# A change to a kernel

A Trainium2 kernel in raw Bass. Each change is traced through the code before it is run; then its result is given, and at the end why.

## The inputs

The reference program's inputs, by name, type and shape:

~~~text
L0_attn_x: float32 [4, 1024, 128]
L0_attn_w_in: float32 [128, 128]
L0_attn_log_lambda: float32 [128]
L0_attn_w_out: float32 [128, 128]
L0_attn_D_skip: float32 [128]
L0_attn_ln1_g: float32 [128]
L0_attn_ln1_b: float32 [128]
L0_attn_ln2_g: float32 [128]
L0_attn_ln2_b: float32 [128]
L0_attn_w1: float32 [256, 128]
L0_attn_b1: float32 [256]
L0_attn_w2: float32 [128, 256]
L0_attn_b2: float32 [128]
L0_ffn_router_w: float32 [128, 64]
L0_ffn_shared_gate_w: float32 [128, 64]
L0_ffn_shared_up_w: float32 [128, 64]
L0_ffn_shared_down_w: float32 [64, 128]
L0_ffn_expert_gate_k: float32 [64, 128, 64]
L0_ffn_expert_up_k: float32 [64, 128, 64]
L0_ffn_expert_down_k: float32 [64, 64, 128]
L1_ffn_router_w: float32 [32, 128]
L1_ffn_router_bias: float32 [32]
L1_ffn_gate_w: float32 [32, 128, 128]
L1_ffn_up_w: float32 [32, 128, 128]
L1_ffn_down_w: float32 [32, 128, 128]
L1_ffn_sgate_w: float32 [512, 128]
L1_ffn_sup_w: float32 [512, 128]
L1_ffn_sdown_w: float32 [128, 512]
~~~

## The kernel

This version passes the check below. Parts that the changes do not touch are left out, as marked.

~~~python
import concourse.bass as bass
from concourse import mybir
from contextlib import ExitStack
P = 128
SEQS, T, D = 4, 1024, 128
CH = 512
NT = CH // P
HALVES = T // CH
CHUNKS = SEQS * HALVES
TILES = SEQS * T // P
E0, I0 = 64, 64
E1 = 32
# ... lines 13 to 16 left out
HEADS, HD = 16, 8
HG = HEADS // 4
VW = HD + 1
# ... lines 20 to 27 left out
M_BANK, Y_BANK = 4, 5
A_BANK, B_BANK, O_BANK = 6, 7, 7
# ... lines 30 to 32 left out
V0_STEPS = HALVES * (PRE0_STEPS + 1) + 1
V1_STEPS = HALVES * (PRE1_STEPS + 1 + HG)
STEPS = [[(g, k) for g in range(HG) for k in range(NT * (half + 1))] for half in range(HALVES)]
STEP0 = [0, len(STEPS[0])]
ALL_STEPS = len(STEPS[0]) + len(STEPS[1])
# ... lines 38 to 53 left out
class Beside:
    def __init__(self, parts=iter(())):
        self.parts = parts
        self.due = next(parts, None)
    def after(self, unit):
        while self.due is not None and self.due <= unit:
            self.due = next(self.parts, None)
def two_layers(nc, x, weights0, weights1, small, vectors, bias1, constants, x1, out):
    F, R, I = mybir.dt.float32, mybir.dt.float32r, mybir.dt.int32
    ALU, ACT, AX = mybir.AluOpType, mybir.ActivationFunctionType, mybir.AxisListType
    ctx = ExitStack()
    with ctx:
# ... lines 66 to 70 left out
        x_res = sb("x_res", [P, NT, D])
        w_hi = sb("w_hi", [P, U1, 3, P], R)
        w_lo = sb("w_lo", [P, U1, 3, P], R)
# ... lines 74 to 76 left out
        h_hi = sb("h_hi", [P, 2, CH], R)
        h_lo = sb("h_lo", [P, 2, CH], R)
# ... lines 79 to 96 left out
        rows = sb("rows", [P, NT, D])
        g_t = sb("g_t", [P, CH])
        heads_out = sel_raw = g_t
        s_rows = sb("s_rows", [P, 2, NT, D])
# ... lines 101 to 120 left out
        ps = ctx.enter_context(nc.psum_tensor("ps", [P, 8, 512], F))
        s_small, s_xln, s_xres = sem("s_small"), sem("s_xln"), sem("s_xres")
        s_stage = [sem(f"s_stage{i}") for i in range(RING)]
        s_store = [sem("s_store0"), sem("s_store1")]
# ... lines 125 to 131 left out
        L = [{n: sem(f"{n}{i}") for n in names} for i in range(2)]
        unit = "pe_g pe_u pe_m gate_act gate_done prod_done hid_done hhi_done hlo_done pe_down".split()
        N = [{n: sem(f"{n}{i}") for n in unit} for i in range(2)]
# ... lines 135 to 138 left out
        logit_done, score_exp, val_done, y_tanh = map(sem, "logit_done score_exp val_done y_tanh".split())
        pe_stack, q_done, k_done = sem("pe_stack"), sem("q_done"), sem("k_done")
        pe_s, exp_done, causal_done = sem("pe_s"), sem("exp_done"), sem("causal_done")
        pe_pv, o_done, pe_ot, so_done = sem("pe_pv"), sem("o_done"), sem("pe_ot"), sem("so_done")
        def nth(b, half, per_chunk, k):
            return b * (HALVES * per_chunk) + (half * per_chunk + k)
# ... lines 145 to 148 left out
        def causal_after(half, s):
            before = 2 * sum(diagonal(0, k) for _, k in STEPS[0]) * half
            return before + 2 * sum(diagonal(half, k) for _, k in STEPS[half][:s + 1])
        ALL_CAUSAL = causal_after(1, len(STEPS[1]) - 1)
        def last_of_group(half, s):
            return 0 <= s < len(STEPS[half]) and STEPS[half][s][1] == NT * (half + 1) - 1
        UNITS, MASKED, ORDER = (U0, U1), (M0, M1), ((ORDER0, ORDER0), ORDER1)
        def slot(layer, half, t):
            return (half * UNITS[layer] + t) % 2
# ... lines 158 to 160 left out
            return r, 16 * (t // RING + 1) if not layer else 16 * ((t + U0) // RING + 1)
        block = ctx.enter_context(nc.Block())
        @block.sync
# ... lines 164 to 170 stand in the diff
                    if t >= RING:
                        sp.wait_ge(wlo_done[layer], t - RING + 1)
                    elif layer:
                        sp.wait_ge(wlo_done[0], U0 - RING + t + 1)
                    r, _ = staged(layer, t)
                    sp.dma_start(stage[:, r, :], src[t, :, :]).then_inc(s_stage[r], 16)
# ... lines 177 to 211 stand in the diff
            nc.scalar.activation(lam[:, 0:1], vec[:, V_LL:V_LL + 1], ACT.Exp, scale=-1.0).then_inc(setup_act, 1)
            nc.scalar.activation(sel[:, :, :].rearrange("p a b -> p (a b)"), sel_raw[:, :], ACT.Copy).then_inc(setup_act, 1)
            nc.scalar.activation(onehot1[:, :], cst[0:2 * E1, C_OH1:C_OH1 + E1], ACT.Copy).then_inc(setup_act, 1)
            def split_hi(layer, t):
                r, count = staged(layer, t)
                act.wait_ge(s_stage[r], count)
                if layer and t < U0:
                    act.wait_ge(N[0]["pe_down"], nth(SEQS - 1, 1, U0, t + 1))
                nc.scalar.activation(w_hi[:, t, :, :].rearrange("p a b -> p (a b)"), stage[:, r, :],
                                     ACT.Copy).then_inc(whi_done[layer], 1)
            def normalise(src, dst, done):
                for t in range(NT):
                    last = nc.scalar.activation(dst[:, t, :], src[:, t, :], ACT.Identity, bias=shift[:, t:t + 1],
                                                scale=rstd[:, 1, t:t + 1])
                last.then_inc(done, 1)
            def prelude0(b, half):
                c = L[0]
                def at(k, per=1):
                    return nth(b, half, per, k)
                yield 3
                act.wait_ge(c["norm_done"], at(1, 3))
                normalise(x_ln, xn, c["xn_done"])
                yield 6
                act.wait_ge(c["pe_xt"], at(1))
                nc.scalar.activation(x_hi[:, half, :], ps[:, A_BANK, :], ACT.Copy).then_inc(c["xhi_done"], 1)
                yield 8
                act.wait_ge(c["norm_done"], at(2, 3))
                normalise(xn, rows, u0_done)
                yield 9
                act.wait_ge(c["pe_logits"], at(1))
                nc.scalar.activation(aff[:, :, :].rearrange("p t e -> p (t e)"), ps[:, A_BANK, 0:NT * E0], ACT.Exp,
                                     scale=-1.0).then_inc(aff_exp, 1)
                yield 10
                act.wait_ge(pe_ut, at(1))
                nc.scalar.activation(u_t, ps[:, B_BANK, :], ACT.Identity, bias=vec[:, V_B1:V_B1 + 1],
                                     scale=vec[:, V_G1:V_G1 + 1]).then_inc(u_done, 1)
                yield 12
                act.wait_ge(pe_up, at(1))
                nc.scalar.activation(v_t, ps[:, A_BANK, :], ACT.Copy, scale=lam[:, 2:3]).then_inc(v_done, 1)
                yield 20
                act.wait_ge(c["norm_done"], at(3, 3))
                normalise(x2, rows, h0_done)
                yield 22
                act.wait_ge(pe_ht, at(1))
                nc.scalar.activation(v_t, ps[:, B_BANK, :], ACT.Identity, bias=vec[:, V_B2:V_B2 + 1],
                                     scale=vec[:, V_G2:V_G2 + 1]).then_inc(h_done, 1)
                yield 23
                act.wait_ge(c["pe_mask"], at(1))
                nc.scalar.activation(mask_t[:, half, :], ps[:, A_BANK, :], ACT.Copy).then_inc(c["mask_done"], 1)
                yield 25
                for i, bank in enumerate((A_BANK, B_BANK)):
                    act.wait_ge(pe_f, at(i + 1, 2))
                    nc.scalar.activation(relu[:, i, :], ps[:, bank, :], ACT.Relu,
                                         bias=vec[:, V_FB + i:V_FB + i + 1]).then_inc(relu_done, 1)
                yield 27
                act.wait_ge(pe_z2, at(1))
                nc.scalar.activation(z_t, ps[:, A_BANK, :], ACT.Identity, bias=vec[:, V_B:V_B + 1]).then_inc(z2_done, 1)
            def prelude1(b, half):
                c = L[1]
                def at(k, per=1):
                    return nth(b, half, per, k)
                yield 6
                act.wait_ge(c["norm_done"], at(1))
                normalise(x_ln, xn, c["xn_done"])
                yield 8
                act.wait_ge(c["pe_xt"], at(1))
                nc.scalar.activation(x_hi[:, half, :], ps[:, A_BANK, :], ACT.Copy).then_inc(c["xhi_done"], 1)
                yield 15
                act.wait_ge(logit_done, at(1))
                nc.scalar.activation(aff[:, :, 0:E1], aff[:, :, 0:E1], ACT.Exp).then_inc(score_exp, 1)
# ... lines 282 to 297 stand in the diff
                        nc.scalar.activation(g_t[:, :], ps[:, Y_BANK, :], ACT.Tanh, scale=0.5).then_inc(y_tanh, 1)
                for kind, t in ORDER[layer][half]:
# ... lines 300 to 315 stand in the diff
                            split_hi(1, t - 3)
                    elif kind == "stack":
                        act.wait_ge(pe_stack, nth(b, half, HG, t + 1))
                        nc.scalar.activation(q_stack[:, t, :], ps[:, 2 * pair_of(layer, half, kind, t), :],
                                             ACT.Copy).then_inc(q_done, 1)
                    elif t < len(STEPS[half]):
# ... lines 322 to 351 stand in the diff
            def link(ins):
                ins.then_inc(v_step, 1)
                state["n"] += 1
                dve.wait_ge(v_step, state["b"] + state["n"])
            def link_alone(ins):
                link(ins)
                dve.sem_inc(waited_dve, 1)
            def norm(src, done, first, second, third):
                yield first
                for t in range(NT):
                    last = nc.vector.bn_stats(stats[:, t, :], src[:, t, :])
                link_alone(last)
                for t in range(NT):
                    last = nc.vector.bn_aggr(mv[:, t, :], stats[:, t, :])
                link(last)
                link(nc.vector.tensor_scalar(var[:, :], mv[:, :, 1], LN_EPS, None, ALU.add))
                yield second
                link(nc.vector.tensor_scalar(rstd[:, 0, :].bitcast(I), var[:, :].bitcast(I), -0.5, 1597463007.0,
                                             ALU.mult, ALU.add))
                for i in range(3):
                    y, y2 = rstd[:, i % 2, :], rstd[:, (i + 1) % 2, :]
                    link(nc.vector.tensor_tensor(newton[:, :], y, y, ALU.mult))
                    if i == 1:
                        yield third
                    link(nc.vector.scalar_tensor_tensor(out=newton[:, :], in0=newton[:, :], scalar=-0.5, in1=var[:, :],
                                                        op0=ALU.mult, op1=ALU.mult))
                    link(nc.vector.scalar_tensor_tensor(out=y2, in0=newton[:, :], scalar=1.5, in1=y,
                                                        op0=ALU.add, op1=ALU.mult))
                nc.vector.scalar_tensor_tensor(out=shift[:, :], in0=mv[:, :, 0], scalar=-1.0, in1=rstd[:, 1, :],
                                               op0=ALU.mult, op1=ALU.mult).then_inc(done, 1)
# ... lines 382 to 391 left out
            def prelude0(b, half):
# ... lines 393 to 395 left out
                def ln2():
                    yield 4
                    dve.wait_ge(c["xn_done"], at(1))
# ... lines 399 to 419 left out
                for t in range(NT):
                    last = nc.vector.max(top8[:, t, :], aff[:, t, :])
# ... lines 422 to 426 left out
                nc.vector.tensor_tensor_scan(y_t, lam[:, 0:1].to_broadcast([P, CH]), v_t,
                                             carry[:, 0:1] if half else 0.0, ALU.mult, ALU.add).then_inc(y_scan, 1)
                yield 13
                for t in range(NT):
                    last = nc.vector.match_replace(picked[:, t, :], top8[:, t, :], aff[:, t, :], -1.0)
# ... lines 432 to 434 left out
                nc.vector.scalar_tensor_tensor(out=z_t, in0=u_t, scalar=vec[:, V_D:V_D + 1], in1=ps[:, B_BANK, :],
                                               op0=ALU.mult, op1=ALU.add).then_inc(z_done, 1)
# ... lines 437 to 449 left out
                nc.vector.tensor_tensor(s_rows[:, half, :, :], x2, bank_rows(B_BANK), ALU.add).then_inc(s_done, 1)
            def prelude1(b, half):
                c = L[1]
                def at(k, per=1):
                    return nth(b, half, per, k)
                yield 3
                dve.wait_ge(s_xln, 16 * at(1 + CHUNKS))
                yield from norm(x_ln, c["norm_done"], 3, 4, 5)
                yield 8
                dve.wait_ge(c["xhi_done"], at(1))
                nc.vector.tensor_tensor(x_lo[:, half, :], ps[:, A_BANK, :], x_hi[:, half, :].bitcast(F),
                                        ALU.subtract).then_inc(c["xlo_done"], 1)
                yield 14
                dve.wait_ge(c["pe_logits"], at(1))
                lg = aff[:, :, 0:E1]
                link(nc.vector.tensor_tensor(lg, ps[:, A_BANK, 0:NT * E1].rearrange("p (t e) -> p t e", t=NT),
                                             bias_sb[:, :].unsqueeze(1).to_broadcast([P, NT, E1]), ALU.add))
                link(nc.vector.tensor_reduce(rsum[:, 0, :], lg, AX.X, ALU.max))
                nc.vector.tensor_tensor(lg, lg, spread(rsum[:, 0, :], E1), ALU.subtract).then_inc(logit_done, 1)
                yield 15
                dve.wait_ge(score_exp, at(1))
                link(nc.vector.tensor_reduce(rsum[:, 0, :], lg, AX.X, ALU.add))
                link(nc.vector.reciprocal(rsum[:, 1, :], rsum[:, 0, :]))
                link_alone(nc.vector.tensor_tensor(scores1[:, :, 0:E1], lg, spread(rsum[:, 1, :], E1), ALU.mult))
                yield 16
                for t in range(NT):
                    last = nc.vector.max(top8[:, t, :], scores1[:, t, 0:E1])
                link(last)
                link_alone(nc.vector.memset(top8[:, :, 4:8], -1.0))
                yield 17
                for t in range(NT):
                    last = nc.vector.match_replace(aff[:, t, 0:E1 + 4], top8[:, t, :], scores1[:, t, :], -2.0)
                link(last)
                yield 18
                pk = picked[:, :, 0:E1]
                link(nc.vector.scalar_tensor_tensor(out=pk, in0=aff[:, :, 0:E1], scalar=0.0, in1=scores1[:, :, 0:E1],
                                                    op0=ALU.max, op1=ALU.subtract))
                link(nc.vector.tensor_reduce(rsum[:, 0, :], pk, AX.X, ALU.add))
                link(nc.vector.tensor_scalar(rsum[:, 1, :], rsum[:, 0, :], -1e-12, None, ALU.min))
                yield 19
                mask_rows(pk, E1, c)
            def split_lo(layer, t):
                dve.wait_ge(whi_done[layer], t + 1)
                r, _ = staged(layer, t)
# ... lines 494 to 511 stand in the diff
                    a = slot(layer, half, t)
                    bank = 2 * pair_of(layer, half, "unit", t)
                    g, hd = gate[:, a, :], hid[:, a, :]
                    dve.wait_ge(n["gate_act"], nth(b, half, units, t + 1))
                    if layer:
                        nc.vector.scalar_tensor_tensor(out=g, in0=g, scalar=1.0, in1=ps[:, bank, :], op0=ALU.add,
                                                       op1=ALU.mult).then_inc(n["gate_done"], 1)
                        dve.wait_ge(n["gate_done"], nth(b, half, units, t + 1))
                    dve.wait_ge(n["pe_u"], nth(b, half, units, t + 1))
                    if t < masked:
# ... lines 522 to 535 stand in the diff
                                          xn[:, :, :].rearrange("p t (h c) -> p t h c", c=HD)).then_inc(val_done, 1)
# ... lines 537 to 545 stand in the diff
                            split_lo(1, t - 4)
                    elif kind == "stack":
                        dve.wait_ge(pe_stack, nth(b, half, HG, t + 1))
                        nc.vector.tensor_copy(k_stack[:, t, half * CH:(half + 1) * CH],
                                              ps[:, 2 * pair_of(layer, half, kind, t) + 1, :]).then_inc(k_done, 1)
                    else:
                        if last_of_group(half, t - 1):
                            dve.wait_ge(pe_pv, b * ALL_STEPS + STEP0[half] + t)
                            nc.vector.tensor_copy(heads_out[:, :], ps[:, O_BANK, :]).then_inc(o_done, 1)
                        if last_of_group(half, t - 3):
                            g = STEPS[half][t - 3][0]
                            dve.wait_ge(pe_ot, nth(b, half, HG, g + 1))
                            o = ps[:, A_BANK, :].rearrange("p (t j c) -> p t j c", t=NT, j=4)
                            link(nc.vector.reciprocal(rden[:, :, :], o[:, :, :, HD]))
                            nc.vector.tensor_tensor(
# ... lines 561 to 567 stand in the diff
                beside.after(units)
            dve.wait_ge(s_small, 80)
# ... lines 570 to 576 left out
            dve.wait_ge(setup_act, 1)
            link(nc.vector.tensor_scalar(lam[:, 1:2], lam[:, 0:1], 1.0, None, ALU.add))
# ... lines 579 to 617 stand in the diff
                            pool.wait_ge(exp_done, b * (2 * ALL_STEPS) + 2 * step + p + 1)
                            pool.sem_inc(waited_pool, 1)
                            part = prob[:, step % 2, 2 * p:2 * p + 2, c0:c0 + P]
# ... lines 621 to 637 stand in the diff
            def transposes(bank, src, done):
                for t in range(NT):
                    last = nc.tensor.transpose(ps[:, bank, t * P:(t + 1) * P], src(t), ident)
                last.then_inc(done, 1)
            def split3(dst, w0, w1, m0, m1, start, stop):
                mm(dst, w0, m0, start=start, stop=False)
                mm(dst, w0, m1, start=False, stop=False)
                return mm(dst, w1, m0, start=False, stop=stop)
            def logits(experts, c0, half):
                for t in range(NT):
                    dst = ps[:, A_BANK, t * experts:(t + 1) * experts]
# ... lines 649 to 651 left out
                    for i, (x_, w_) in enumerate(terms):
                        last = mm(dst, x_, w_, start=i == 0, stop=i == 3)
                return last
            a_read = []
            def use_a(reader):
                for waited in a_read:
                    pe.wait_ge(*waited)
                a_read[:] = [reader]
            def prelude0(b, half):
                c = L[0]
                def at(k, per=1):
# ... lines 663 to 672 stand in the diff
                logits(E0, 0, half).then_inc(c["pe_logits"], 1)
                yield 9
                pe.wait_ge(u0_done, at(1))
                transposes(B_BANK, lambda t: rows[:, t, :], pe_ut)
# ... lines 677 to 688 left out
                transposes(B_BANK, lambda t: rows[:, t, :], pe_ht)
# ... lines 690 to 695 left out
                for i, bank in enumerate((A_BANK, B_BANK)):
                    mm(ps[:, bank, :], small_sb[:, S_W1 + i * P:S_W1 + (i + 1) * P], v_t,
# ... lines 698 to 700 left out
                for i in range(2):
                    last = mm(ps[:, A_BANK, :], small_sb[:, S_W2 + i * P:S_W2 + (i + 1) * P], relu[:, i, :],
                              start=i == 0, stop=i == 1)
                last.then_inc(pe_z2, 1)
# ... lines 705 to 707 left out
            def prelude1(b, half):
                c = L[1]
                def at(k, per=1):
                    return nth(b, half, per, k)
                yield 7
                pe.wait_ge(c["xn_done"], at(1))
                use_a((c["xlo_done"], at(1)))
                transposes(A_BANK, lambda t: xn[:, t, :], c["pe_xt"])
                yield 14
                use_a((logit_done, at(1)))
                logits(E1, E0, half).then_inc(c["pe_logits"], 1)
                yield 21
# ... lines 720 to 745 stand in the diff
                    step, c0 = STEP0[half] + s, first_col(half, k)
                    pe.wait_ge(exp_done, b * (2 * ALL_STEPS) + 2 * step + 2)
                    if diagonal(half, k):
                        pe.wait_ge(causal_done, b * ALL_CAUSAL + causal_after(half, s))
                    if k == 0 and g > 0:
                        pe.wait_ge(o_done, nth(b, half, HG, g))
                    for j in range(4):
                        last = mm(ps[32 * j:32 * j + VW, O_BANK, c0:CH], values[:, k, 4 * g + j, :],
# ... lines 754 to 769 stand in the diff
                        else:
# ... lines 771 to 777 stand in the diff
                rest = None
                for kind, t in ORDER[layer][half]:
                    if rest is not None and (kind != "step" or t >= len(STEPS[half])):
# ... lines 781 to 798 stand in the diff
                            last = mm(ps[:, bank + which, :], sel[r, 2 * which + 1, :], xl[r, :], start=False, stop=True)
                        last.then_inc(pe_stack, 1)
                    else:
                        if t < len(STEPS[half]):
                            g, k = STEPS[half][t]
                            step, c0 = STEP0[half] + t, first_col(half, k)
                            if k == 0:
                                pe.wait_ge(q_done, nth(b, half, HG, g + 1))
                                pe.wait_ge(k_done, nth(b, half, HG, g + 1))
                            for p in range(2):
                                if p == 1:
                                    if rest is not None:
                                        rest_of_unit(rest)
# ... lines 812 to 818 stand in the diff
                                              q_stack[r, g, c0:CH], start=True, stop=True)
                                last.then_inc(pe_s, 1)
                        if t == len(STEPS[half]):
                            values_product(t - 1)
                        if last_of_group(half, t - 2):
                            g = STEPS[half][t - 2][0]
                            pe.wait_ge(o_done, nth(b, half, HG, g + 1))
                            use_a((so_done, nth(b, half, HG, g + 1)))
# ... lines 827 to 854 stand in the diff
        i = 0
        for half, order in enumerate(orders):
            for kind, t in order:
                uses = 0 if kind == "step" and t >= len(STEPS[half]) else 2 if kind == "step" else 1
                for p in range(uses):
                    table[layer, half, kind, t, p] = i % 2
# ... lines 861 to 864 left out
def pair_of(layer, half, kind, t, p=0):
    return PAIRS[layer, half, kind, t, p]
def _units(parts, units):
    import numpy as np
    w = np.zeros((units, P, 3, P), np.float32)
# ... lines 870 to 873 left out
    return w.reshape(units, P, 3 * P)
# ... lines 875 to 886 left out
def kernel(**inputs):
# ... lines 888 to 919 left out
    x1 = nc.dram_tensor("x1_dram", (SEQS * T, D), mybir.dt.float32, kind="Internal").ap()
# ... lines 921 to 923 left out
~~~

## The check

Each version is built for the chip and then run in the instruction-level simulator with its race detector on. The run must end, and the outputs must be finite and agree with the reference within bounds. A version can fail by a data race, a semaphore race, a deadlock, NaN or inf, wrong values, a read of memory that it has not written, or a refusal by the build. The simulator fills memory that was never written with NaN and refuses most reads of bytes that still belong to an earlier tile. The race detector takes semaphore waits and drains, with what follows from them, as order. Queue order serves between TensorE's matmuls and transposes, except in the row-tile case below; on another engine it does not order a compute instruction's write after an earlier compute instruction's read, whatever the distance. It also counts as data races, when nothing orders them, two engines on one PSUM bank and 32-partition quadrant, reads included; two matmuls from different row tiles of one tiling mode into one bank and quadrant; and two Pool instructions in which different Q7 cores both read or both write the same 16 partitions, the cores being counted from each operand's start partition. A wait on an engine's compute instruction covers its earlier compute instructions. Most reads of SBUF or PSUM bytes last written under another tensor's name are refused, padding included.

## Change 1, to the kernel above

~~~diff
--- before.py
+++ after.py
@@ -164,7 +164,7 @@
         def _(sp):
             def tiles(dram, b, half):
                 return dram.rearrange("(t p) d -> p t d", p=P)[:, bass.ds(b * (2 * NT) + half * NT, NT), :]
-            def load_ln(src, layer, b, half):
+            def load_ln(src, b, half):
                 sp.dma_start(x_ln[:, :, :], tiles(src, b, half)).then_inc(s_xln, 16)
             def load_units(layer, src):
                 for t in range(UNITS[layer]):
@@ -177,35 +177,39 @@
             def wait_alone(semaphore, count):
                 sp.wait_ge(semaphore, count)
                 sp.sem_inc(waited_sp, 1)
-            def sequence(layer, b, src, dst, load_next, units=None):
-                c = L[layer]
-                wait_alone(c["xn_done"], nth(b, 0, 1, 1))
-                load_ln(src, layer, b, 1)
-                sp.dma_start(x_res[:, :, :], tiles(src, b, 0)).then_inc(s_xres, 16)
-                if load_next is not None:
-                    wait_alone(c["xn_done"], nth(b, 1, 1, 1))
-                    load_next()
-                for half in range(HALVES):
-                    if half:
-                        sp.dma_start(x_res[:, :, :], tiles(src, b, half)).then_inc(s_xres, 16)
-                        if units is not None:
-                            units()
-                    wait_alone(c["x_new"], nth(b, half, 1, 1))
-                    sp.dma_start(tiles(dst, b, half), x_res[:, :, :]).then_inc(s_store[layer], 16)
-                    wait_alone(s_store[layer], 16 * nth(b, half, 1, 1))
+            def load_res(src, b, half):
+                sp.dma_start(x_res[:, :, :], tiles(src, b, half)).then_inc(s_xres, 16)
+            def next_ln(layer, b, half, src, next_b, next_half):
+                wait_alone(L[layer]["xn_done"], nth(b, half, 1, 1))
+                load_ln(src, next_b, next_half)
+            def store(layer, b, half, dst):
+                wait_alone(L[layer]["x_new"], nth(b, half, 1, 1))
+                sp.dma_start(tiles(dst, b, half), x_res[:, :, :]).then_inc(s_store[layer], 16)
+                wait_alone(s_store[layer], 16 * nth(b, half, 1, 1))
+            def rows(layer, src, dst, last_loads, units):
+                load_res(src, 0, 0)
+                next_ln(layer, 0, 0, src, 0, 1)
+                with sp.Fori(0, SEQS - 1) as b:
+                    next_ln(layer, b, 1, src, b + 1, 0)
+                    store(layer, b, 0, dst)
+                    load_res(src, b, 1)
+                    next_ln(layer, b + 1, 0, src, b + 1, 1)
+                    store(layer, b, 1, dst)
+                    load_res(src, b + 1, 0)
+                last_loads()
+                store(layer, SEQS - 1, 0, dst)
+                load_res(src, SEQS - 1, 1)
+                units()
+                store(layer, SEQS - 1, 1, dst)
             sp.dma_start(cst[:, :], constants[:, 0:C_SEL]).then_inc(s_small, 16)
-            load_ln(x, 0, 0, 0)
+            load_ln(x, 0, 0)
             sp.dma_start(vec[:, :], vectors).then_inc(s_small, 16)
             sp.dma_start(sel_raw[:, :], constants[:, C_SEL:C_END]).then_inc(s_small, 16)
             sp.dma_start(small_sb[:, :], small).then_inc(s_small, 16)
             sp.dma_start(bias_sb[:, :], bias1.partition_broadcast(P)).then_inc(s_small, 16)
             load_units(0, weights0)
-            with sp.Fori(0, SEQS - 1) as b:
-                sequence(0, b, x, x1, lambda: load_ln(x, 0, b + 1, 0))
-            sequence(0, SEQS - 1, x, x1, lambda: load_ln(x1, 1, 0, 0), lambda: load_units(1, weights1))
-            with sp.Fori(0, SEQS - 1) as b:
-                sequence(1, b, x1, out, lambda: load_ln(x1, 1, b + 1, 0))
-            sequence(1, SEQS - 1, x1, out, None)
+            rows(0, x, x1, lambda: next_ln(0, SEQS - 1, 1, x1, 0, 0), lambda: load_units(1, weights1))
+            rows(1, x1, out, lambda: None, lambda: None)
         @block.scalar
         def _(act):
             act.wait_ge(s_small, 80)
@@ -282,16 +286,16 @@
                 yield 22
                 act.wait_ge(c["pe_mask"], at(1))
                 nc.scalar.activation(mask_t[0:2 * E1, half, :], ps[0:2 * E1, A_BANK, :], ACT.Copy).then_inc(c["mask_done"], 1)
-            def chunk(layer, b, half, beside, next_weights=False):
+            def chunk(layer, b, half, beside, first=False, last=False, next_weights=False):
                 n, c, units = N[layer], L[layer], UNITS[layer]
-                def hi(half, t):
+                def hi(t):
                     a = slot(layer, half, t)
                     act.wait_ge(n["hid_done"], nth(b, half, units, t + 1))
-                    if half or t >= 2:
+                    if not first or t >= 2:
                         act.wait_ge(n["pe_down"], nth(b, half, units, t - 1))
                     nc.scalar.activation(h_hi[:, a, :], hid[:, a, :], ACT.Copy).then_inc(n["hhi_done"], 1)
-                def experts_out(half):
-                    act.wait_ge(n["pe_down"], nth(b, half, units, units))
+                def experts_out(k):
+                    act.wait_ge(n["pe_down"], nth(b, half, units, k * units))
                     if layer == 0:
                         nc.scalar.activation(g_t[:, :], ps[:, Y_BANK, :], ACT.Silu).then_inc(c["y_done"], 1)
                     else:
@@ -300,16 +304,14 @@
                     if kind == "unit":
                         a = slot(layer, half, t)
                         act.wait_ge(n["pe_g"], nth(b, half, units, t + 1))
-                        if half or t >= 2:
+                        if not first or t >= 2:
                             act.wait_ge(n["hid_done"], nth(b, half, units, t - 1))
                         nc.scalar.activation(gate[:, a, :], ps[:, 2 * pair_of(layer, half, kind, t), :],
                                              ACT.Tanh if layer else ACT.Silu,
                                              scale=0.5 if layer else 1.0).then_inc(n["gate_act"], 1)
-                        if t >= 1:
-                            hi(half, t - 1)
-                        elif half:
-                            hi(0, units - 1)
-                        if half and t == 1:
+                        if not first or t >= 1:
+                            hi(t - 1)
+                        if not first and t == 1:
                             experts_out(0)
                         beside.after(t)
                         if next_weights and t >= 3:
@@ -322,30 +324,30 @@
                         step, c0 = STEP0[half] + t, first_col(half, STEPS[half][t][1])
                         for p in range(2):
                             act.wait_ge(pe_s, b * (2 * ALL_STEPS) + 2 * step + p + 1)
-                            if step >= 2 and p == 0:
+                            if (not first or t >= 2) and p == 0:
                                 act.wait_ge(pe_pv, b * ALL_STEPS + step - 1)
                             bank = 2 * pair_of(layer, half, kind, t, p)
                             nc.scalar.activation(prob[:, step % 2, 2 * p:2 * p + 2, c0:CH], ps[:, bank:bank + 2, c0:CH],
                                                  ACT.Exp, scale=HD ** -0.5).then_inc(exp_done, 1)
-                if half:
-                    hi(1, units - 1)
+                if last:
+                    hi(units - 1)
                     experts_out(1)
                 beside.after(units)
             for t in range(U0):
                 split_hi(0, t)
             Beside(prelude0(0, 0)).after(U0)
+            chunk(0, 0, 0, Beside(prelude0(0, 1)), first=True)
             with act.Fori(0, SEQS - 1) as b:
-                chunk(0, b, 0, Beside(prelude0(b, 1)))
                 chunk(0, b, 1, Beside(prelude0(b + 1, 0)))
-            chunk(0, SEQS - 1, 0, Beside(prelude0(SEQS - 1, 1)))
-            chunk(0, SEQS - 1, 1, Beside(prelude1(0, 0)), next_weights=True)
+                chunk(0, b + 1, 0, Beside(prelude0(b + 1, 1)))
+            chunk(0, SEQS - 1, 1, Beside(prelude1(0, 0)), last=True, next_weights=True)
             for t in range(U0 - 3, U1):
                 split_hi(1, t)
+            chunk(1, 0, 0, Beside(prelude1(0, 1)), first=True)
             with act.Fori(0, SEQS - 1) as b:
-                chunk(1, b, 0, Beside(prelude1(b, 1)))
                 chunk(1, b, 1, Beside(prelude1(b + 1, 0)))
-            chunk(1, SEQS - 1, 0, Beside(prelude1(SEQS - 1, 1)))
-            chunk(1, SEQS - 1, 1, Beside())
+                chunk(1, b + 1, 0, Beside(prelude1(b + 1, 1)))
+            chunk(1, SEQS - 1, 1, Beside(), last=True)
         @block.vector
         def _(dve):
             state = {"n": 0, "b": 0}
@@ -494,18 +496,18 @@
                 nc.vector.tensor_tensor(w_lo[:, t, :, :].rearrange("p a b -> p (a b)"), stage[:, r, :],
                                         w_hi[:, t, :, :].rearrange("p a b -> p (a b)").bitcast(F),
                                         ALU.subtract).then_inc(wlo_done[layer], 1)
-            def chunk(layer, b, half, beside, next_weights=False):
+            def chunk(layer, b, half, beside, first=False, last=False, next_weights=False):
                 n, c, units, masked = N[layer], L[layer], UNITS[layer], MASKED[layer]
-                def experts_out(half):
-                    dve.wait_ge(y_tanh, nth(b, half, 1, 1))
+                def experts_out(k):
+                    dve.wait_ge(y_tanh, nth(b, half, 1, k))
                     nc.vector.scalar_tensor_tensor(out=g_t[:, :], in0=g_t[:, :], scalar=1.0, in1=ps[:, Y_BANK, :],
                                                    op0=ALU.add, op1=ALU.mult).then_inc(c["y_done"], 1)
-                def residual(half):
-                    dve.wait_ge(c["pe_gt"], nth(b, half, 1, 1))
-                    dve.wait_ge(s_xres, 16 * nth(b, half, 1, 1 + layer * CHUNKS))
+                def residual(k):
+                    dve.wait_ge(c["pe_gt"], nth(b, half, 1, k))
+                    dve.wait_ge(s_xres, 16 * nth(b, half, 1, k + layer * CHUNKS))
                     link(nc.vector.scalar_tensor_tensor(
                         out=rows[:, :, :].rearrange("p t d -> p (t d)"),
-                        in0=s_rows[:, half, :, :].rearrange("p t d -> p (t d)"), scalar=0.5 if layer else 1.0,
+                        in0=s_rows[:, half if k else 1 - half, :, :].rearrange("p t d -> p (t d)"), scalar=0.5 if layer else 1.0,
                         in1=ps[:, A_BANK, :], op0=ALU.mult, op1=ALU.mult))
                     nc.vector.tensor_tensor(x_res[:, :, :], x_res[:, :, :], rows[:, :, :], ALU.add).then_inc(c["x_new"], 1)
                 def hidden(t):
@@ -522,14 +524,14 @@
                         nc.vector.tensor_tensor(g, g, ps[:, bank + 1, :], ALU.mult).then_inc(n["prod_done"], 1)
                         dve.wait_ge(n["prod_done"], nth(b, half, masked, t + 1))
                         dve.wait_ge(n["pe_m"], nth(b, half, masked, t + 1))
-                    if half or t >= 2:
+                    if not first or t >= 2:
                         dve.wait_ge(n["hlo_done"], nth(b, half, units, t - 1))
                     other = ps[:, M_BANK if t < masked else bank + 1, :]
                     if layer:
-                        last = nc.vector.scalar_tensor_tensor(out=hd, in0=g, scalar=0.5, in1=other, op0=ALU.mult, op1=ALU.mult)
+                        ins = nc.vector.scalar_tensor_tensor(out=hd, in0=g, scalar=0.5, in1=other, op0=ALU.mult, op1=ALU.mult)
                     else:
-                        last = nc.vector.tensor_tensor(hd, g, other, ALU.mult)
-                    last.then_inc(n["hid_done"], 1)
+                        ins = nc.vector.tensor_tensor(hd, g, other, ALU.mult)
+                    ins.then_inc(n["hid_done"], 1)
                 if layer:
                     dve.wait_ge(c["xn_done"], nth(b, half, 1, 1))
                     nc.vector.tensor_copy(values[:, half * NT:(half + 1) * NT, :, 0:HD],
@@ -537,9 +539,9 @@
                 for kind, t in ORDER[layer][half]:
                     if kind == "unit":
                         hidden(t)
-                        if layer and half and t == 1:
+                        if layer and not first and t == 1:
                             experts_out(0)
-                        if half and t == 3:
+                        if not first and t == 3:
                             residual(0)
                         beside.after(t)
                         if next_weights and t >= 4:
@@ -561,7 +563,7 @@
                                 s_rows[:, half, :, g * 32:(g + 1) * 32].rearrange("p t (j c) -> p t j c", j=4),
                                 o[:, :, :, 0:HD], rden[:, :, :].unsqueeze(3).to_broadcast([P, NT, 4, HD]),
                                 ALU.mult).then_inc(so_done, 1)
-                if half:
+                if last:
                     if layer:
                         experts_out(1)
                     residual(1)
@@ -579,39 +581,37 @@
             link(nc.vector.reciprocal(lam[:, 0:1], lam[:, 1:2]))
             nc.vector.tensor_scalar(lam[:, 2:3], lam[:, 0:1], -1.0, 1.0, ALU.mult, ALU.add).then_inc(setup_dve, 1)
             Beside(prelude0(0, 0)).after(U0)
-            def sequences(layer, per_sequence, pre):
+            def inner(layer, per_sequence, pre):
                 before = state["n"]
                 with dve.Fori(0, SEQS - 1) as b:
                     state.update(n=before, b=b * per_sequence)
-                    chunk(layer, b, 0, Beside(pre(b, 1)))
                     chunk(layer, b, 1, Beside(pre(b + 1, 0)))
+                    chunk(layer, b + 1, 0, Beside(pre(b + 1, 1)))
                 if state["n"] - before != per_sequence:
                     raise ValueError(f"layer {layer}: {state['n'] - before} steps a sequence")
                 state.update(n=before + (SEQS - 1) * per_sequence, b=0)
-            sequences(0, V0_STEPS, prelude0)
-            chunk(0, SEQS - 1, 0, Beside(prelude0(SEQS - 1, 1)))
-            chunk(0, SEQS - 1, 1, Beside(prelude1(0, 0)), next_weights=True)
+            chunk(0, 0, 0, Beside(prelude0(0, 1)), first=True)
+            inner(0, V0_STEPS, prelude0)
+            chunk(0, SEQS - 1, 1, Beside(prelude1(0, 0)), last=True, next_weights=True)
             for t in range(U0 - 4, U1):
                 split_lo(1, t)
-            sequences(1, V1_STEPS, prelude1)
-            chunk(1, SEQS - 1, 0, Beside(prelude1(SEQS - 1, 1)))
-            chunk(1, SEQS - 1, 1, Beside())
+            chunk(1, 0, 0, Beside(prelude1(0, 1)), first=True)
+            inner(1, V1_STEPS, prelude1)
+            chunk(1, SEQS - 1, 1, Beside(), last=True)
         @block.gpsimd
         def _(pool):
-            def chunk(layer, b, half):
+            def chunk(layer, b, half, first=False, last=False):
                 n, units = N[layer], UNITS[layer]
-                def lo(half, t):
+                def lo(t):
                     a = slot(layer, half, t)
                     pool.wait_ge(n["hhi_done"], nth(b, half, units, t + 1))
-                    if half or t >= 2:
+                    if not first or t >= 2:
                         pool.wait_ge(n["pe_down"], nth(b, half, units, t - 1))
                     nc.gpsimd.tensor_tensor(h_lo[:, a, :], hid[:, a, :], h_hi[:, a, :].bitcast(F),
                                             ALU.subtract).then_inc(n["hlo_done"], 1)
                 for kind, t in ORDER[layer][half]:
-                    if kind == "unit" and t >= 1:
-                        lo(half, t - 1)
-                    elif kind == "unit" and half:
-                        lo(0, units - 1)
+                    if kind == "unit" and (not first or t >= 1):
+                        lo(t - 1)
                     elif kind == "step" and t < len(STEPS[half]) and diagonal(half, STEPS[half][t][1]):
                         step, c0 = STEP0[half] + t, first_col(half, STEPS[half][t][1])
                         for p in range(2):
@@ -621,17 +621,19 @@
                             nc.gpsimd.affine_select(out=part, in_=part, compare_op=ALU.is_ge, fill=0.0, base=0,
                                                     pattern=[[0, 2], [1, P]], channel_multiplier=-1)\
                                 .then_inc(causal_done, 1)
-                if half:
-                    lo(1, units - 1)
+                if last:
+                    lo(units - 1)
             for t in range(U0):
                 pool.wait_ge(whi_done[0], t + 1)
                 nc.gpsimd.tensor_tensor(w_lo[:, t, :, :].rearrange("p a b -> p (a b)"), stage[:, t % RING, :],
                                         w_hi[:, t, :, :].rearrange("p a b -> p (a b)").bitcast(F),
                                         ALU.subtract).then_inc(wlo_done[0], 1)
             for layer in range(2):
-                with pool.Fori(0, SEQS) as b:
-                    for half in range(HALVES):
-                        chunk(layer, b, half)
+                chunk(layer, 0, 0, first=True)
+                with pool.Fori(0, SEQS - 1) as b:
+                    chunk(layer, b, 1)
+                    chunk(layer, b + 1, 0)
+                chunk(layer, SEQS - 1, 1, last=True)
         @block.tensor
         def _(pe):
             mm = nc.tensor.matmul
@@ -663,10 +665,9 @@
                     return nth(b, half, per, k)
                 yield 5
                 pe.wait_ge(c["xn_done"], at(1))
-                if not half:
-                    x_new = nth(b, half, 1, -1)
-                    if not isinstance(x_new, int) or x_new > 0:
-                        pe.wait_ge(c["x_new"], x_new)
+                x_new = nth(b, half, 1, -1)
+                if not isinstance(x_new, int) or x_new > 0:
+                    pe.wait_ge(c["x_new"], x_new)
                 transposes(A_BANK, lambda t: xn[:, t, :], c["pe_xt"])
                 yield 8
                 pe.wait_ge(c["xlo_done"], at(1))
@@ -720,26 +721,35 @@
                 pe.wait_ge(c["mask_rows"], at(1))
                 use_a((c["mask_done"], at(1)))
                 transposes(A_BANK, lambda t: msk[:, t, :], c["pe_mask"])
-            released = []
-            def chunk(layer, b, half, beside):
+            def pair_readers(layer, b, half):
+                n = N[layer]
+                for kind, t in ORDER[layer][half]:
+                    if kind == "unit":
+                        yield ((n["prod_done"], nth(b, half, MASKED[layer], t + 1)) if t < MASKED[layer] else
+                               (n["hid_done"], nth(b, half, UNITS[layer], t + 1)),)
+                    elif kind == "stack":
+                        yield (q_done, nth(b, half, HG, t + 1)), (k_done, nth(b, half, HG, t + 1))
+                    elif t < len(STEPS[half]):
+                        for p in range(2):
+                            yield ((exp_done, b * (2 * ALL_STEPS) + 2 * (STEP0[half] + t) + p + 1),)
+            def chunk(layer, b, half, beside, first=False, last=False):
                 n, c, units, masked = N[layer], L[layer], UNITS[layer], MASKED[layer]
-                if not half:
-                    released.clear()
-                def pair(kind, t, p, *readers):
-                    i = len(released)
-                    for waited in released[i - 2] if i >= 2 else ():
+                before = [()] * 2 if first else list(pair_readers(layer, *((b, 0) if half else (b - 1, 1))))[-2:]
+                readers = iter(before + list(pair_readers(layer, b, half)))
+                def pair(kind, t, p=0):
+                    for waited in next(readers):
                         pe.wait_ge(*waited)
-                    released.append(readers)
                     return 2 * pair_of(layer, half, kind, t, p)
-                def down(half, t):
-                    a = slot(layer, half, t)
+                def down(t):
+                    a, w = slot(layer, half, t), t % units
                     pe.wait_ge(n["hlo_done"], nth(b, half, units, t + 1))
-                    split3(ps[:, Y_BANK, :], w_hi[:, t, 2, :], w_lo[:, t, 2, :], h_hi[:, a, :], h_lo[:, a, :],
-                           t == 0, t == units - 1).then_inc(n["pe_down"], 1)
-                def gate_rows(half):
+                    split3(ps[:, Y_BANK, :], w_hi[:, w, 2, :], w_lo[:, w, 2, :], h_hi[:, a, :], h_lo[:, a, :],
+                           w == 0, w == units - 1).then_inc(n["pe_down"], 1)
+                def gate_rows(k):
                     if layer:
-                        use_a((c["x_new"], nth(b, half, 1, 1)))
-                    pe.wait_ge(c["y_done"], nth(b, half, 1, 1))
+                        pe.wait_ge(so_done, nth(b, half, HG, k * HG))
+                        a_read[:] = [(c["x_new"], nth(b, half, 1, k))]
+                    pe.wait_ge(c["y_done"], nth(b, half, 1, k))
                     transposes(A_BANK, lambda t: g_t[:, t * P:(t + 1) * P], c["pe_gt"])
                 def values_product(s):
                     g, k = STEPS[half][s]
@@ -754,16 +764,14 @@
                                   prob[:, step % 2, j, c0:CH], start=k == 0, stop=k == NT * (half + 1) - 1)
                     last.then_inc(pe_pv, 1)
                 def rest_of_unit(t):
-                    if t == 2 and half:
+                    if t == 2 and not first:
                         pe.wait_ge(c["y_done"], nth(b, half, 1, 0))
-                    if t >= 2:
-                        down(half, t - 2)
-                    elif half:
-                        down(0, units - 2 + t)
+                    if t >= 2 or not first:
+                        down(t - 2)
                     if t < masked:
                         if t == 0:
                             pe.wait_ge(c["mask_done"], nth(b, half, 1, 1))
-                        if half or t >= 1:
+                        if not first or t >= 1:
                             pe.wait_ge(n["hid_done"], nth(b, half, units, t))
                         if layer == 0:
                             last = mm(ps[:, M_BANK, :], sel0[:, t * P:(t + 1) * P], mask_t[:, half, :], start=True, stop=True)
@@ -771,7 +779,7 @@
                             last = mm(ps[:, M_BANK, :], onehot1[:, t:t + 1].to_broadcast([2 * E1, P]),
                                       mask_t[0:2 * E1, half, :], start=True, stop=True)
                         last.then_inc(n["pe_m"], 1)
-                    if half and t == 2:
+                    if t == 2 and not first:
                         gate_rows(0)
                     beside.after(t)
                 xh, xl = x_hi[:, half, :], x_lo[:, half, :]
@@ -781,18 +789,16 @@
                         rest_of_unit(rest)
                         rest = None
                     if kind == "unit":
-                        if not half:
+                        if first:
                             pe.wait_ge(wlo_done[layer], t + 1)
-                        reader = (n["prod_done"], nth(b, half, masked, t + 1)) if t < masked else \
-                            (n["hid_done"], nth(b, half, units, t + 1))
-                        bank = pair(kind, t, 0, reader)
+                        bank = pair(kind, t)
                         split3(ps[:, bank, :], w_hi[:, t, 0, :], w_lo[:, t, 0, :], xh, xl, True, True).then_inc(n["pe_g"], 1)
                         split3(ps[:, bank + 1, :], w_hi[:, t, 1, :], w_lo[:, t, 1, :], xh, xl, True, True).then_inc(n["pe_u"], 1)
                         rest = t
                     elif kind == "stack":
                         if t == 0:
                             pe.wait_ge(val_done, nth(b, half, 1, 1))
-                        bank = pair(kind, t, 0, (q_done, nth(b, half, HG, t + 1)), (k_done, nth(b, half, HG, t + 1)))
+                        bank = pair(kind, t)
                         r = slice(32 * t, 32 * t + 32)
                         for which in range(2):
                             mm(ps[:, bank + which, :], sel[r, 2 * which, :], xh[r, :], start=True, stop=False)
@@ -812,7 +818,7 @@
                                         rest = None
                                     if t >= 1:
                                         values_product(t - 1)
-                                bank = pair(kind, t, p, (exp_done, b * (2 * ALL_STEPS) + 2 * step + p + 1))
+                                bank = pair(kind, t, p)
                                 for j in (2 * p, 2 * p + 1):
                                     r = slice(32 * j, 32 * j + 32)
                                     last = mm(ps[:, bank + j % 2, c0:CH], k_stack[r, g, k * P:(k + 1) * P],
@@ -827,28 +833,27 @@
                             transposes(A_BANK, lambda t: heads_out[:, t * P:(t + 1) * P], pe_ot)
                 if rest is not None:
                     rest_of_unit(rest)
-                if half:
-                    down(1, units - 2)
-                    down(1, units - 1)
+                if last:
+                    down(units - 2)
+                    down(units - 1)
                     gate_rows(1)
                 beside.after(units)
             pe.wait_ge(s_small, 80)
             pe.wait_ge(setup_dve, 3)
             Beside(prelude0(0, 0)).after(U0)
+            chunk(0, 0, 0, Beside(prelude0(0, 1)), first=True)
             with pe.Fori(0, SEQS - 1) as b:
-                chunk(0, b, 0, Beside(prelude0(b, 1)))
                 chunk(0, b, 1, Beside(prelude0(b + 1, 0)))
-            chunk(0, SEQS - 1, 0, Beside(prelude0(SEQS - 1, 1)))
+                chunk(0, b + 1, 0, Beside(prelude0(b + 1, 1)))
             a_read[:] = [(L[0]["x_new"], CHUNKS - 1)]
-            chunk(0, SEQS - 1, 1, Beside(prelude1(0, 0)))
+            chunk(0, SEQS - 1, 1, Beside(prelude1(0, 0)), last=True)
             pe.wait_ge(setup_act, 3)
             a_read.clear()
+            chunk(1, 0, 0, Beside(prelude1(0, 1)), first=True)
             with pe.Fori(0, SEQS - 1) as b:
-                chunk(1, b, 0, Beside(prelude1(b, 1)))
                 chunk(1, b, 1, Beside(prelude1(b + 1, 0)))
-                a_read.clear()
-            chunk(1, SEQS - 1, 0, Beside(prelude1(SEQS - 1, 1)))
-            chunk(1, SEQS - 1, 1, Beside())
+                chunk(1, b + 1, 0, Beside(prelude1(b + 1, 1)))
+            chunk(1, SEQS - 1, 1, Beside(), last=True)
 def _pairs():
     table = {}
     for layer, orders in enumerate(((ORDER0, ORDER0), ORDER1)):
~~~

### Trace

1. The hunks, in order.
 - SP: `load_ln` loses its `layer` argument. `sequence` becomes `load_res`/`next_ln`/`store`/`rows` (x_ln, x_res, x1, s_xln, s_xres, s_store, xn_done, x_new).
 - ACT `chunk`: gains `first`, `last`; `hi`, `experts_out` take relative indices (gate, h_hi, g_t, prob, Y_BANK).
 - DVE `chunk`: same flags; `experts_out(k)`, `residual(k)` with `s_rows[:, half if k else 1 - half]`; the local `last` in `hidden` becomes `ins`; loops regrouped in `inner`.
 - Pool `chunk`: same flags, `lo(t)`, peeled loop.
 - PE: `prelude0` waits on x_new for both halves; `pair_readers` replaces `released`; `down`, `gate_rows`, `rest_of_unit` take relative indices; the tail runs under `if last:`; loops peeled.

2. SP counts. Is the k-th load still chunk k? x_ln in layer 0: (0,0), (0,1), then for b=0..2 (b+1,0), (b+1,1), which is 8, and x1 (0,0) is the 9th. Layer 1's `16 * at(1 + CHUNKS)` with b=0, half=0 is 16·9, a match. x_res: (0,0), then (b,1), (b+1,0) three times, then (3,1): 8. `residual(0)` in chunk (1,0) waits 16·2, which is chunk (0,1). Each `load_res` after the first in a layer follows a `store` that waits for its own DMA, and layer 1's first follows layer 0's last store. Closed.

3. SP cycles. Does `store(b,1)` block a load that its own x_new needs? x_new of (b,1) comes at unit 3 of chunk (b+1,0). It needs x_res (b,1), issued earlier by `load_res(src, b, 1)`. The norm at yield 3 is called after `residual(0)` and needs x_ln (b+1,1), issued by the preceding `next_ln`. No cycle.

4. Slots across the new boundary 1→0. `slot(layer, 0, -1)` is (-1)%2 = 1; the last unit of half 1 used (2U-1)%2 = 1. For half 1, (U-1)%2 on both sides. `w = t % units` sends -2 to units-2. `prob` slots: 16+32 = 48 steps a sequence, even, so `step % 2` continues. Closed by the arithmetic.

5. PSUM pairs. `readers = iter(before + ...)` gives use i the readers of use i-2. Does pair parity continue from half 1 to half 0? Layer 0 has ORDER0 twice, so an even total. Layer 1 has 2·U1, plus 8 stacks, plus 96 step uses, if each unit and stack occurs once per half: even. Closed as far as the printed lines show; ORDER1 itself is left out.

6. DVE step count. A trip now holds preludes (b+1,0) and (b+1,1) and one residual link in each chunk. Before, it held both preludes and two residual links in the half-1 chunk. The sum is equal, so `state["n"] - before != per_sequence` does not raise.

7. A_BANK in layer 1. `gate_rows` now waits `so_done` at `k * HG` and drops what `a_read` held. Could a mask read be the dropped one? `rest_of_unit(0)` has `pe.wait_ge(c["mask_done"], nth(b, half, 1, 1))`, before unit 2's `gate_rows(0)`, as unit 0 is masked. Whether a group of steps ends before unit 2 depends on ORDER1, left out, so this rests open but is not needed below.

8. g_t and Y_BANK. In a non-first chunk ACT's `experts_out(0)` waits `pe_down` at `nth(b, half, units, 0)`, the previous chunk's last `down`. PE waits `y_done` at `nth(b, half, 1, 0)` before `down(0)`. Both counts equal the completed chunks. Closed.

9. The new flag as a Python name. On DVE the diff renames `last` to `ins`, although there it is local to the nested `hidden`. Which engines assign `last` in the body of `chunk` itself, between the parameter and the test? ACT's and Pool's printed bodies do not. PE's does, in the stack branch: `last = mm(ps[:, bank + which, :], sel[r, 2 * which + 1, :], ...)` and `last.then_inc(pe_stack, 1)`; and in the step branch: `last = mm(ps[:, bank + j % 2, c0:CH], ...)` and `last.then_inc(pe_s, 1)`. Both stand directly in the `for kind, t in ORDER[layer][half]` loop. The assignment in `values_product` is local to that nested function and harmless.

10. Effect on PE. The tail is `if last:` with `down(units - 2)`, `down(units - 1)`, `gate_rows(1)`. In layer 0 the preludes do the non-unit work and the stack and step semaphores belong to layer 1's attention, so `last` keeps its argument there. In layer 1 every chunk runs stacks and steps, so on leaving the loop `last` is the final matmul's instruction object. Such an object, used only for `then_inc`, is true in a Python test unless its class says otherwise. So `chunk(1, 0, 0, Beside(prelude1(0, 1)), first=True)` emits the tail although `last=False` was passed.

11. Run layer 1, chunk (0,0), with U = U1. PE emits units 0..U-1, whose `rest_of_unit` does `down(0)` to `down(U-3)`. The tail then does `down(U-2)`: wait hlo_done ≥ U-1. Pool does `lo(U-2)` at unit U-1, after ACT's `hi(U-2)` at unit U-1. That is met. `down(U-1)` then waits hlo_done ≥ U.

12. Who gives hlo_done its U-th increment? Pool's `lo(U-1)`. In chunk (0,0) Pool's own `last` is False, so its tail is skipped. It comes as `lo(-1)` at unit 0 of chunk (0,1), behind `pool.wait_ge(n["hhi_done"], nth(b, half, units, t + 1))` with half=1, t=-1, that is hhi_done ≥ U. The U-th hhi_done is ACT's `hi(-1)` in chunk (0,1), issued after ACT's gate activation of unit 0, which waits `act.wait_ge(n["pe_g"], nth(b, half, units, t + 1))`: pe_g ≥ U+1. Only PE's unit 0 of chunk (0,1) makes that increment.

13. The cycle: PE at `down(U-1)` waits for Pool; Pool waits for ACT's `hi(-1)`; ACT waits on pe_g = U+1; PE's matmul for it stands behind the blocked wait in PE's stream. The Trainium skill says each engine has its own instruction stream and they synchronise only through semaphores, so nothing steps past that wait. Could another instruction raise hlo_done of layer 1? Only `lo` increments it. No schedule escapes.

14. Is anything met earlier? Layer 0 runs with correct flags and the counts of steps 2 to 8. ACT's, DVE's and Pool's tails follow their own untouched flags. The extra tail also emits `gate_rows(1)` with an early y_done wait, but PE never gets there. The emission is plain Python with legal operands, so the build has no obvious ground for refusal.

15. Forecast: the pipelining across sequences is sound in the printed counts, but on PE the matmul variable overwrites the `last` parameter. In layer 1's first chunk PE then waits for an hlo_done increment that needs PE's own next unit. This is certain on every schedule; the `a_read` question of step 7 is only possible and later. The run hangs.

Verdict before the run: it deadlocks (chance of passing: 3 in 100).

### Result

The version deadlocked.

~~~text
DeadlockException: Deadlock detected!
simulate(): machine quiescent with 13 timeline(s) still parked — deadlock:
  Core 0: PE waits for PL, PL waits for ACT, ACT waits for PE.
  The program has branches, so an instruction said to be still to come may never run.
  Core 0: PE is stuck at I-12700 (Matmult, kernel.py:645): hlo_done1 (Sem161) is 35 and must be >= 36. PL I-8698 (TensorTensor, kernel.py:610) would add 1, but comes 1 instruction after I-8696, where PL is stuck; 108 more instructions would add to it.
  Core 0: PL is stuck at I-8696 (RegisterAlu, just before kernel.py:610): hhi_done1 (Sem160) is 35 and must be >= 36. ACT I-1988 (Activation, kernel.py:296) would add 1, but comes 6 instructions after I-1972, where ACT is stuck; 108 more instructions would add to it.
  Core 0: ACT is stuck at I-1972 (Activation, kernel.py:321): pe_stack (Sem186) is 4 and must be >= 5. PE I-12727 (Matmult, kernel.py:805) would add 1, but comes 15 instructions after I-12700, where PE is st
~~~

## Trying a fix

Steps 9 to 13 found it: PE's stack and step matmuls rebind `last`. PE awaits `hlo_done1` 36 at 35, and PL awaits `hhi_done1` 36 at 35. ACT awaits `pe_stack` 5 at 4, not step 12's `pe_g`. The message is cut in ACT's line. Separate names restore the flag.

~~~diff
--- before.py
+++ after.py
@@ -803,6 +803,6 @@
                         for which in range(2):
                             mm(ps[:, bank + which, :], sel[r, 2 * which, :], xh[r, :], start=True, stop=False)
-                            last = mm(ps[:, bank + which, :], sel[r, 2 * which + 1, :], xl[r, :], start=False, stop=True)
-                        last.then_inc(pe_stack, 1)
+                            ins = mm(ps[:, bank + which, :], sel[r, 2 * which + 1, :], xl[r, :], start=False, stop=True)
+                        ins.then_inc(pe_stack, 1)
                     else:
                         if t < len(STEPS[half]):
@@ -822,7 +822,7 @@
                                 for j in (2 * p, 2 * p + 1):
                                     r = slice(32 * j, 32 * j + 32)
-                                    last = mm(ps[:, bank + j % 2, c0:CH], k_stack[r, g, k * P:(k + 1) * P],
+                                    ins = mm(ps[:, bank + j % 2, c0:CH], k_stack[r, g, k * P:(k + 1) * P],
                                               q_stack[r, g, c0:CH], start=True, stop=True)
-                                last.then_inc(pe_s, 1)
+                                ins.then_inc(pe_s, 1)
                         if t == len(STEPS[half]):
                             values_product(t - 1)
~~~

Both assignments directly in PE's `chunk` are renamed, so `if last:` tests the parameter and only each layer's final chunk emits the tail. The nested functions keep their own local `last`. No instruction or count changes otherwise. The remaining risk is what the deadlock hid in layer 1: the `a_read` replacement in `gate_rows` and reuse of `g_t` across the boundary, both resting partly on the left-out ORDER1. The mask and `so_done` waits seem to cover them, so a pass is likely. Chance of passing: 85 in 100.

The patched version passed the check.

The run confirms the cause: with the two loop assignments and their increments renamed, `if last:` tests the parameter again and the check passes; the patched version was not run on a chip. The patch cures the fault. It adds no wait and gives up none of the change's overlap across sequences. The forecast's weighing of `a_read` and `g_t` leans on the left-out ORDER1. Only the whole patch was tried, so neither renaming is proven alone.

## Why change 1 failed

In Python a parameter and every assignment directly in the function's body share one local name, and an ordinary object tests true. That rule comes from the code's language. Before the change the tail stood under `if half:`, and the loop never assigns `half`, so rebinding `last` there was harmless.

A chip would hang too (not run): the Trainium skill's architecture page gives each engine its own instruction stream, synchronised only by semaphores.

The trace in hindsight. The forecast was right. Steps 9 and 10 decided it: the matmul assigned to `last` makes the flag true; steps 11 and 12 found the wait, and the printed 35 and 36 fit U1 = 36.

Step 13 is false in "ACT waits on pe_g = U+1": ACT stands at the wait for pe_stack, before the unit-0 activation. PE's blocked stream still holds the missing increment, so the cycle is unchanged. That step guessed that no stack precedes unit 0; ORDER1 is left out. Step 12 holds: `hi(-1)` does come after the unit-0 activation, only not as ACT's first stop. Step 10's claim that layer 0 runs no stacks also rests on an unprinted order, and the stop in layer 1 supports it. Step 8's "Both counts equal the completed chunks" is literally true only of `y_done`: the `pe_down` count is `units` times that number, which leaves its conclusion as it was.

The patched version leaves step 7's `a_read` lines as they were, so its pass speaks against that doubt in the simulator.

To carry over. When a change adds a parameter to a long builder function, search that function's own body, on each engine separately, for assignments to the same name that can run before the parameter is read; assignments inside nested functions do not count unless they declare the name `nonlocal`.
